# A change to a kernel

A Trainium2 kernel in raw Bass. Each change is traced through the code before it is run; then its result is given, and at the end why.

## The inputs

From the reference program:

~~~python
kernel_name = 'mk_flamingo_gated_d2_seqx_r8_eb2b2c'
~~~

The reference program's inputs, by name, type and shape:

~~~text
x: float32 [32, 128, 128]
ctx_1024: float32 [32, 77, 128]
mask_SxS2_bk1: bool [128, 77]
g_xattn: float32 [2]
g_ffn: float32 [2]
L0_xattn_w_q: float32 [128, 128]
L0_xattn_w_k: float32 [128, 128]
L0_xattn_w_v: float32 [128, 128]
L0_ffn_Wg: float32 [128, 8]
L0_ffn_W1: float32 [8, 128, 256]
L0_ffn_b1: float32 [8, 256]
L0_ffn_W2: float32 [8, 256, 128]
L0_ffn_b2: float32 [8, 128]
L1_xattn_wq: float32 [128, 128]
L1_xattn_bq: float32 [128]
L1_xattn_wk: float32 [128, 128]
L1_xattn_bk: float32 [128]
L1_xattn_wv: float32 [128, 128]
L1_xattn_bv: float32 [128]
L1_xattn_wo: float32 [128, 128]
L1_xattn_bo: float32 [128]
L1_ffn_W_gate_router: float32 [128, 8]
L1_ffn_expert_bias: float32 [8]
L1_ffn_Wg: float32 [8, 128, 96]
L1_ffn_Wu: float32 [8, 128, 96]
L1_ffn_Wd: float32 [8, 96, 128]
L1_ffn_Wg_s: float32 [128, 96]
L1_ffn_Wu_s: float32 [128, 96]
L1_ffn_Wd_s: float32 [96, 128]
~~~

## The kernel

This version passes the check below. Parts that the changes do not touch are left out, as marked.

~~~python
from contextlib import ExitStack
import concourse.bass as bass
from concourse import mybir
F32 = mybir.dt.float32
F32R = mybir.dt.float32r
BF16 = mybir.dt.bfloat16
F16 = mybir.dt.float16
U8 = mybir.dt.uint8
ALU = mybir.AluOpType
ACT = mybir.ActivationFunctionType
AX = mybir.AxisListType
P = 128
D = 128
NB = 32
TG = 4
NG = NB // TG
# ... lines 17 to 20 left out
E = 8
HC = 2
# ... lines 23 to 35 left out
class Group:
    def __init__(self, i, c):
        self.i, self.c, self.parity = i, c, c % 2
    def at(self, n, k):
        return n * self.c + k if self.i is None else self.i * (2 * n) + (n * self.c + k)
    def pair(self, n, k):
        return n * (self.c // 2) + k if self.i is None else self.i * n + (n * (self.c // 2) + k)
# ... lines 43 to 46 left out
    def cols(self, n):
        return bass.ds(self.at(n, 0), n)
def pipeline(eng, step):
    step(Group(None, 0), None, None)
    step(Group(None, 1), Group(None, 0), None)
    with eng.Fori(0, (NG - 2) // 2) as i:
        step(Group(i, 2), Group(i, 1), Group(i, 0))
        step(Group(i, 3), Group(i, 2), Group(i, 1))
    step(None, Group(None, NG - 1), Group(None, NG - 2))
    step(None, None, Group(None, NG - 1))
class Link:
    def __init__(self, eng, sem, g, n):
        self.eng, self.sem, self.g, self.n, self.k = eng, sem, g, n, 0
    def __call__(self, ins, wait=None):
# ... lines 61 to 69 left out
WIDTH = dict(wg0=P, b2=P, sel0=E * P, w1=E * HC * P, w2=E * HC * P, wq=NC4 * P, wg1=P, sel1=FC * P,
             wgu=2 * FC * P, wd=FC * P)
WCOL, NW = {}, 0
# ... lines 73 to 75 left out
WPIECE = NW // NG
assert WPIECE * NG == NW and WCOL["wg0"][1] <= WPIECE
def flamingo_kernel(nc, x, ctxT, mask, gates, ident_in, part_in, rank_in, weights, wq0, wk0, wv0T,
                    b1, bqs, wks, bks, wvT, bv, woT, bo, ebias, out):
# ... lines 80 to 83 left out
    def new_scope():
        if scope[0] is not ctx:
            scope[0].close()
        scope[0] = ExitStack()
    def sem(name):
        return ctx.enter_context(nc.semaphore(name))
    with ctx:
        psum = ctx.enter_context(nc.psum_tensor("psum", [P, 8, 512], F32))
        bank = [psum[:, i, :] for i in range(8)]
        x_all = sb("x_all", [P, NB, D])
        xh = sb("xh", [P, NG, GT], F32R)
        xl = sb("xl", [P, NG, GT], F32R)
        logits = sb("logits", [P, NB, E])
        sc_h = sb("sc_h", [P, NB, E], F32R)
        sc_l = sb("sc_l", [P, NB, E], F32R)
        ident = sb("ident", [P, P])
        ident_bf = sb("ident_bf", [P, P], BF16)
        part = sb("part", [P, 2])
        bqlo = sb("bqlo", [P, NC4])
        bklo = sb("bklo", [P, NC4])
        rank = sb("rank", [P, E])
        gate_in = sb("gate_in", [P, 4])
        tg = sb("tg", [P, 4])
        bias_hr = sb("bias_hr", [P, 1])
        zero_col = sb("zero_col", [P, 1])
        half_neg = sb("half_neg", [P, TG])
        w_wq0 = sb("w_wq0", [P, P])
        w_wk0 = sb("w_wk0", [P, P])
        w_m0 = sb("w_m0", [P, P])
        w_wv0 = sb("w_wv0", [P, P])
        b1s = sb("b1s", [P, E, HC])
        w_hi, w_lo = sb("w_hi", [P, NW], F32R), sb("w_lo", [P, NW], F32R)
        def wpart(name):
            c0, c1 = WCOL[name]
            return w_hi[:, c0:c1], w_lo[:, c0:c1]
# ... lines 119 to 130 left out
        bo_all = sb("bo_all", [1, P])
        ones_row = sb("ones_row", [1, P])
        eb1 = sb("eb1", [P, E])
        mask_u8 = sb("mask_u8", [P, S2], U8)
        mask_f = sb("mask_f", [P, SK])
        mask_bf = sb("mask_bf", [P, SK], BF16)
        some_key = sb("some_key", [P, 1])
        exp_scale = sb("exp_scale", [P, 1])
        ctxg = sb("ctxg", [P, 2, GK])
        stats = sb("stats", [P, 2, TG, 6])
        mv = sb("mv", [P, 2, TG, 2])
        vpe = sb("vpe", [P, 2, TG])
        rstd = sb("rstd", [P, 2, TG])
        xn = sb("xn", [P, 2, TG, D])
        lt_s = sb("lt_s", [P, 2, GT])
        ss = sb("ss", [P, 2, TG, P])
        st = sb("st", [P, 2, GT], F32R)
# ... lines 148 to 153 stand in the diff
        s_pool = sem("pool_chain")
        s_split = sem("weights_split")
        s_dvec = sem("dve_setup_chain")
        s_dve_setup = sem("dve_setup_done")
        s_tanh = sem("tanh_done")
        s_m0 = sem("m0_product")
        s_m0e = sem("m0_copied")
        s_out = [sem("out_stored0"), sem("out_stored1")]
        s_route = sem("routing_done")
# ... lines 163 to 171 stand in the diff
        block = ctx.enter_context(nc.Block())
        sp_parts, act_parts, dve_parts, pe_parts, pool_parts = [], [], [], [], []
        spare_v, spare_q = sb("spare_v", [1, 1]), sb("spare_q", [1, 1])
        def wait_apart(eng, s, value):
            eng.wait_ge(s, value)
            if isinstance(value, int):
                return
            if isinstance(eng, bass.BassVectorEngine):
                eng.memset(spare_v[:], 0.0)
            else:
                eng.tensor_tensor(spare_q[:], half_neg[0:1, 0:1], half_neg[0:1, 0:1], ALU.add)
        class LayerNorm:
            def __init__(self, name, t_bank, bufs, to_split=True, dst=None):
                self.bank, self.bufs, self.split, self.dst = t_bank, bufs, to_split, dst
                self.stats_ready = sem(f"{name}_stats_ready")
                self.rstd_ready = sem(f"{name}_rstd_ready")
                self.xn_ready = sem(f"{name}_xn_ready")
# ... lines 189 to 194 left out
            def dve_stats(self, v, g):
                st, m, _, _, _ = self.bufs
                p = g.parity
                link = Link(v, self.chain, g, 1)
                for t in range(TG):
                    ins = v.bn_stats(st[:, p, t, :], x_all[:, g.tile(t), :])
# ... lines 201 to 203 left out
                ins.then_inc(self.stats_ready, 1)
            def pool_rstd(self, q, g):
                _, m, ve, rs, _ = self.bufs
                p = g.parity
                wait_apart(q, self.stats_ready, g.at(1, 1))
# ... lines 209 to 211 left out
            def dve_norm(self, v, g):
                _, m, _, rs, xo = self.bufs
                p = g.parity
                v.wait_ge(self.rstd_ready, g.at(1, 1))
                for t in range(TG):
                    ins = v.tensor_scalar(xo[:, p, t, :], x_all[:, g.tile(t), :], m[:, p, t, 0:1],
                                          rs[:, p, t:t + 1], ALU.subtract, ALU.mult)
                ins.then_inc(self.xn_ready, 1)
            def pool_norm(self, q, g):
                _, m, _, rs, xo = self.bufs
                p = g.parity
                q.tensor_tensor(xo[:, p], x_all[:, g.tiles(), :],
                                m[:, p, :, 0:1].broadcast_to([P, TG, D]), ALU.subtract).then_inc(self.centred, 1)
# ... lines 225 to 228 left out
            def pe_transpose(self, pe, g):
                xo = self.bufs[4]
                pe.wait_ge(self.xn_ready, g.at(1, 1))
                for t in range(TG):
                    ins = pe.transpose(self.bank[:, t * P:(t + 1) * P], xo[:, g.parity, t, :], ident[:])
                ins.then_inc(self.t_ready, 1)
            def act_high(self, a, g):
                a.wait_ge(self.t_ready, g.at(1, 1))
                if self.split:
                    o = xh[:, g.cols(1), :]
                    a.activation(o, self.bank.rearrange("p (a c) -> p a c", a=1), ACT.Copy).then_inc(self.hi_done, 1)
                else:
                    a.activation(self.dst[:, g.parity, :], self.bank, ACT.Copy).then_inc(self.hi_done, 1)
            def dve_low(self, v, g):
                v.wait_ge(self.hi_done, g.at(1, 1))
                v.tensor_tensor(xl[:, g.cols(1), :], self.bank.rearrange("p (a c) -> p a c", a=1),
                                xh[:, g.cols(1), :].bitcast(F32), ALU.subtract).then_inc(self.lo_done, 1)
        class RouterLogits:
# ... lines 247 to 252 left out
            def pe_product(self, pe, g):
                pe.wait_ge(self.ln.lo_done, g.at(1, 1))
                h, l = xh[:, g.cols(1), :], xl[:, g.cols(1), :]
                o = self.lt_bank.rearrange("p (a c) -> p a c", a=1)
                pe.matmul(o, self.wh, h, start=True, stop=False)
                pe.matmul(o, self.wh, l, start=False, stop=False)
                pe.matmul(o, self.wl, h, start=False, stop=True).then_inc(self.lt_ready, 1)
            def act_copy(self, a, g):
                a.wait_ge(self.lt_ready, g.at(1, 1))
                a.activation(lt_s[:, g.parity, :], self.lt_bank, ACT.Copy).then_inc(self.lt_copied, 1)
            def pe_transpose(self, pe, g):
                pe.wait_ge(self.lt_copied, g.at(1, 1))
                for t in range(TG):
                    ins = pe.transpose(self.lg_bank[:, t * P:(t + 1) * P],
                                       lt_s[:, g.parity, t * P:(t + 1) * P], ident[:])
                ins.then_inc(self.lg_ready, 1)
            def dve_copy(self, v, g):
                v.wait_ge(self.lg_ready, g.at(1, 1))
                v.tensor_copy(logits[:, g.tiles(), :],
                              self.lg_bank.rearrange("p (t e) -> p t e", t=TG)[:, :, 0:E]).then_inc(self.lg_copied, 1)
        def product3(pe, o, wh, wl, h, l, start=True, stop=True):
# ... lines 274 to 300 stand in the diff
            link(v.tensor_copy(mask_f[:, 0:S2], mask_u8[:]))
            v.tensor_scalar(mask_bf[:], mask_f[:], MASK_FILL, None, ALU.mult)
            link(v.tensor_reduce(some_key[:], mask_f[:, 0:S2], AX.X, ALU.min))
# ... lines 304 to 332 stand in the diff
        vpe0, rstd0, xn0 = sb("vpe0", [P, 2, TG]), sb("rstd0", [P, 2, TG]), sb("xn0", [P, 2, TG, D])
        with_a = dict(
            xt=sb("a_xt", [P, 2, GT]), k0=sb("a_k0", [P, 2, GK]), v0=sb("a_v0", [S2, 2, GT]),
            sm=sb("a_sm", [P, 2, TG, S2]), pr=sb("a_pr", [P, 2, TG, S2]), mx=sb("a_mx", [P, 2, TG]),
            rs=sb("a_rs", [P, 2, TG]), ri=sb("a_ri", [P, 2, TG]), rg=sb("a_rg", [P, 2, TG]),
            pt=sb("a_pt", [S2, 2, GT]))
        A = with_a
        a_ctx = [sem("a_ctx_loaded0"), sem("a_ctx_loaded1")]
        a_k_ready, a_v_ready = sem("a_keys_ready"), sem("a_values_ready")
        a_k_done, a_v_done = sem("a_keys_copied"), sem("a_values_copied")
        a_s_ready, a_sub = sem("a_scores_ready"), sem("a_scores_shifted")
        a_exp = sem("a_exp_done")
        a_pt_ready, a_pt_done = sem("a_probs_transposed"), sem("a_probs_copied")
        a_o_ready, a_res = sem("a_out_ready"), sem("a_residual_done")
        a_ch1, a_ch2 = sem("a_chain_max"), sem("a_chain_sum")
        a_rg = sem("a_inverse_ready")
        ln0 = LayerNorm("a_ln0", bank[0], (stats0, mv0, vpe0, rstd0, xn0), to_split=False, dst=A["xt"])
        ln1 = LayerNorm("a_ln1", bank[6], (stats, mv, vpe, rstd, xn))
        lg0 = RouterLogits("a_router", ln1, wg0h, wg0l, bank[7], bank[6])
        def sp_a(sp):
            for g in range(NG):
# ... lines 354 to 359 stand in the diff
        sp_parts.append(sp_a)
        def pool_a(q):
            def step(a, m, t):
                if t:
                    ln1.pool_rstd(q, t)
                if a:
                    ln0.pool_rstd(q, a)
                    pool_split(q, a)
            pipeline(q, step)
        pool_parts.append(pool_a)
        def pe_a(pe):
            def step(a, m, t):
                if m:
                    p = m.parity
                    pe.wait_ge(ln0.hi_done, m.at(1, 1))
                    pe.wait_ge(a_k_done, m.at(1, 1))
                    if not (m.i is None and m.c == 0):
                        pe.wait_ge(a_sub, m.at(1, 0))
                    for b in range(TG):
                        ins = pe.matmul(bank[3][:, b * SK:(b + 1) * SK], A["xt"][:, p, b * P:(b + 1) * P],
                                        A["k0"][:, p, b * SK:(b + 1) * SK], start=True, stop=True)
                    ins.then_inc(a_s_ready, 1)
                if a:
                    p = a.parity
                    first = a.i is None and a.c == 0
                    pe.wait_ge(a_ctx[p], a.pair(16, 16))
                    if not first:
                        pe.wait_ge(a_k_done, a.at(1, 0))
                        pe.wait_ge(a_v_done, a.at(1, 0))
                        pe.wait_ge(ln0.hi_done, a.at(1, 0))
                    pe.matmul(bank[1][:, 0:GK], w_m0[:], ctxg[:, p, :], start=True, stop=True).then_inc(a_k_ready, 1)
                    for b in range(TG):
# ... lines 392 to 398 stand in the diff
                    if not (m.i is None and m.c == 0):
                        pe.wait_ge(a_pt_done, m.at(1, 0))
                    for b in range(TG):
                        ins = pe.transpose(bank[4][0:S2, b * P:(b + 1) * P], A["pr"][:, p, b, :], ident[:])
                    ins.then_inc(a_pt_ready, 1)
                if t:
                    ln1.pe_transpose(pe, t)
                if m:
                    p = m.parity
                    pe.wait_ge(a_pt_done, m.at(1, 1))
                    pe.wait_ge(a_v_done, m.at(1, 1))
                    if not (m.i is None and m.c == 0):
                        pe.wait_ge(a_res, m.at(1, 0))
                    for b in range(TG):
# ... lines 413 to 420 stand in the diff
        pe_parts.append(pe_a)
        def act_a(a_):
            def step(a, m, t):
                if a:
                    p = a.parity
                    a_.wait_ge(a_k_ready, a.at(1, 1))
# ... lines 427 to 433 stand in the diff
                    a_.activation(A["pr"][:, p, :, :], A["sm"][:, p, :, :], ACT.Exp,
# ... lines 435 to 449 stand in the diff
                    v.wait_ge(a_o_ready, t.at(1, 1))
                    for b in range(TG):
                        ins = v.scalar_tensor_tensor(
                            out=x_all[:, t.tile(b), :], in0=bank[5][:, b * P:(b + 1) * P].rearrange("p (a c) -> p a c", a=1),
                            scalar=A["rg"][:, p, b:b + 1], in1=x_all[:, t.tile(b), :], op0=ALU.mult, op1=ALU.add)
                    ins.then_inc(a_res, 1)
                    wait_apart(v, a_res, t.at(1, 1))
                    ln1.dve_stats(v, t)
                if m:
                    p = m.parity
                    v.wait_ge(a_s_ready, m.at(1, 1))
                    s = bank[3][:, 0:GK].rearrange("p (b k) -> p b k", b=TG)[:, :, 0:S2]
                    link = Link(v, a_ch1, m, 1)
                    link(v.tensor_reduce(A["mx"][:, p, :], s, AX.X, ALU.max))
# ... lines 464 to 469 stand in the diff
                if a:
                    if not (a.i is None and a.c < 2):
                        v.wait_ge(ln0.t_ready, a.at(1, -1))
                    ln0.dve_norm(v, a)
                if m:
                    p = m.parity
                    v.wait_ge(a_exp, m.at(1, 1))
# ... lines 477 to 482 stand in the diff
                    ln1.dve_low(v, t)
                    lg0.dve_copy(v, t)
            pipeline(v, step)
        dve_parts.append(dve_a)
        new_scope()
        rt = {n: sb(f"r_{n}", [P, NB, E]) for n in ("val", "pick", "tmp", "first", "second", "sig", "wt")}
        def dve_route(v, layer, base, exp_base, rt, r1):
            k = [base]
            def link(ins):
                k[0] += 1
                ins.then_inc(s_rchain, 1)
                v.wait_ge(s_rchain, k[0])
            def bc(t):
                return t[:].unsqueeze(2).broadcast_to([P, NB, E])
            rankb = rank[:].unsqueeze(1).broadcast_to([P, NB, E])
            def pick(values, best, onehot):
                link(v.tensor_reduce(best[:], values, AX.X, ALU.max))
# ... lines 500 to 505 left out
            else:
# ... lines 507 to 509 left out
                link(v.tensor_tensor(rt["val"][:], rt["sig"][:],
                                     eb1[:].unsqueeze(1).broadcast_to([P, NB, E]), ALU.add))
                values = rt["val"][:]
            pick(values, r1["m"], rt["first"][:])
            link(v.scalar_tensor_tensor(out=rt["wt"][:], in0=rt["first"][:], scalar=TAKEN, in1=values,
                                        op0=ALU.mult, op1=ALU.add))
            pick(rt["wt"][:], r1["m2"], rt["second"][:])
            if layer == 0:
                link(v.tensor_tensor(r1["d"][:], r1["m2"][:], r1["m"][:], ALU.subtract))
# ... lines 519 to 521 left out
                link(v.reciprocal(r1["w1"][:], r1["m"][:]))
                link(v.tensor_tensor(r1["w2"][:], r1["e"][:], r1["w1"][:], ALU.mult))
                link(v.tensor_tensor(rt["pick"][:], rt["first"][:], bc(r1["w1"]), ALU.mult))
                link(v.tensor_tensor(rt["tmp"][:], rt["second"][:], bc(r1["w2"]), ALU.mult))
                link(v.tensor_tensor(rt["wt"][:], rt["pick"][:], rt["tmp"][:], ALU.add))
            else:
                link(v.tensor_tensor(rt["pick"][:], rt["first"][:], rt["second"][:], ALU.add))
                link(v.tensor_tensor(rt["tmp"][:], rt["pick"][:], rt["sig"][:], ALU.mult))
                link(v.tensor_reduce(r1["d"][:], rt["tmp"][:], AX.X, ALU.add))
                link(v.tensor_scalar(r1["m"][:], r1["d"][:], EPS_ROUTE, None, ALU.add))
                link(v.reciprocal(r1["w1"][:], r1["m"][:]))
                link(v.tensor_tensor(rt["wt"][:], rt["tmp"][:], bc(r1["w1"]), ALU.mult))
            gate = tg[:, 2 + layer:3 + layer]
            link(v.tensor_scalar(rt["pick"][:], rt["wt"][:], gate, None, ALU.mult))
            link(v.tensor_copy(sc_h[:], rt["pick"][:]))
            v.tensor_tensor(sc_l[:], rt["pick"][:], sc_h[:].bitcast(F32), ALU.subtract).then_inc(s_route, 1)
            v.wait_ge(s_route, 1 + layer)
# ... lines 539 to 544 stand in the diff
        def act_route0(a):
            a.wait_ge(s_ract, 1)
            a.activation(r1["e"][:], r1["d"][:], ACT.Exp, bias=zero_col[:, 0:1]).then_inc(s_re, 1)
        act_parts.append(act_route0)
        B = dict(hr=sb("b_hr", [P, 2, HC, GT]), hs=sb("b_hs", [P, 2, HC, GT]),
                 hh=sb("b_hh", [P, 2, HC, GT], F32R), hl=sb("b_hl", [P, 2, HC, GT], F32R),
                 y=sb("b_y", [P, 2, GT]))
        class ExpertPass:
            def __init__(self, name, n, y):
                self.n, self.y = n, y
                self.ss_ready = sem(f"{name}_weights_placed")
                self.ss_chain = sem(f"{name}_weights_chain")
                self.st_ready = sem(f"{name}_weights_transposed")
                self.st_done = sem(f"{name}_weights_copied")
                self.z_ready = sem(f"{name}_hidden_ready")
                self.z_read = sem(f"{name}_hidden_read")
                self.bc_ready = sem(f"{name}_spread_ready")
# ... lines 562 to 568 left out
            def first(self, g):
                return g.i is None and g.c == 0
            def before(self, eng, s, g, k, back):
                if g.i is None and self.n * g.c + k - back < 0:
# ... lines 573 to 576 left out
            def dve_place(self, v, a):
                p = a.parity
                if not (a.i is None and a.c < 2):
# ... lines 580 to 582 left out
            def pe_place(self, pe, a, misc):
                pe.wait_ge(self.ss_ready, a.at(1, 1))
                for b in range(TG):
                    ins = pe.transpose(misc[:, b * P:(b + 1) * P], ss[:, a.parity, b, :], ident[:])
                ins.then_inc(self.st_ready, 1)
            def act_place(self, a_, a, misc):
                a_.wait_ge(self.st_ready, a.at(1, 1))
                a_.activation(st[:, a.parity, :], misc, ACT.Copy).then_inc(self.st_done, 1)
            def act_high(self, a_, g, k):
                self.before(a_, self.scaled, g, k, 0)
                self.before(a_, self.used, g, k, 2)
                q = (self.n * g.c + k) % 2
                a_.activation(*self.high(q), ACT.Copy).then_inc(self.hi_done, 1)
            def dve_low(self, v, g, k):
# ... lines 597 to 599 left out
                v.tensor_tensor(o, i0, i1, ALU.subtract).then_inc(self.lo_done, 1)
            def act_y(self, a_, t, ybank):
                a_.wait_ge(self.used, t.at(self.n, self.n))
                a_.activation(self.y[:, t.parity, :], ybank, ACT.Copy).then_inc(self.y_done, 1)
            def pe_y(self, pe, t, misc):
                pe.wait_ge(self.y_done, t.at(1, 1))
                for b in range(TG):
                    ins = pe.transpose(misc[:, b * P:(b + 1) * P], self.y[:, t.parity, b * P:(b + 1) * P], ident[:])
                ins.then_inc(self.yt_ready, 1)
            def dve_residual(self, v, t, misc):
                v.wait_ge(self.yt_ready, t.at(1, 1))
                xt = x_all[:, t.tiles(), :]
                v.tensor_tensor(xt, misc.rearrange("p (b c) -> p b c", b=TG), xt, ALU.add).then_inc(self.res, 1)
                wait_apart(v, self.res, t.at(1, 1))
        Z, SBC, Y, MISC = [bank[0:2], bank[2:4]], [bank[4], bank[5]], bank[6], bank[7]
        xb = ExpertPass("b", E, B["y"])
        Bb = B
        xb.high = lambda q: (Bb["hh"][:, q, :, :], Bb["hs"][:, q, :, :])
        xb.low = lambda q: (Bb["hl"][:, q, :, :], Bb["hs"][:, q, :, :], Bb["hh"][:, q, :, :].bitcast(F32))
        ln2 = LayerNorm("b_ln", MISC, (stats, mv, vpe, rstd, xn))
# ... lines 620 to 625 stand in the diff
                q = e % 2
                h, l = xh[:, g.cols(1), :], xl[:, g.cols(1), :]
                xb.before(pe, xb.z_read, g, e, 2)
                for c in range(HC):
                    o = Z[q][c].rearrange("p (a c) -> p a c", a=1)
                    ins = product3(pe, o, w1s(w1h, e, c), w1s(w1l, e, c), h, l)
                ins.then_inc(xb.z_ready, 1)
                if e == 0:
                    pe.wait_ge(xb.st_done, g.at(1, 1))
                xb.before(pe, xb.scaled, g, e, 2)
                pe.matmul(SBC[q], sel0[:, e, :], st[:, g.parity, :], start=True, stop=True).then_inc(xb.bc_ready, 1)
            def down(g, e):
                q = e % 2
                if e == 0:
                    if not xb.first(g):
                        pe.wait_ge(xb.y_done, g.at(1, 0))
                    pe.matmul(Y, b2h, st[:, g.parity, :], start=True, stop=False)
                    pe.matmul(Y, b2l, st[:, g.parity, :], start=False, stop=False)
# ... lines 644 to 650 left out
            def y_back(a, t):
                if a:
                    pe.wait_ge(xb.st_done, a.at(1, 1))
                elif not xb.first(t):
                    pe.wait_ge(ln2.lo_done, t.at(1, 0))
                xb.pe_y(pe, t, MISC)
            def step(a, m, t):
                for e in range(E if m else LAG):
                    if m:
                        up(m, e)
                    g, k = xb.prev(m, t, e, LAG)
                    if g:
                        down(g, k)
                    if m and e == 1 and a:
                        place(a)
                    if m and e == 4 and t:
                        y_back(a, t)
                    if m and e == 7 and t:
                        ln2.pe_transpose(pe, t)
                if not m:
                    if a:
                        place(a)
                    if t:
                        y_back(a, t)
                        ln2.pe_transpose(pe, t)
# ... lines 676 to 681 stand in the diff
                xb.before(a_, xb.scaled, g, e, 2)
                for c in range(HC):
                    ins = a_.activation(Bb["hr"][:, q, c, :], Z[q][c], ACT.Relu, bias=b1s[:, e, c:c + 1])
                ins.then_inc(xb.z_read, 1)
            def step(a, m, t):
                if m:
                    for e in range(E):
                        if e == LAG and t:
                            xb.act_y(a_, t, Y)
                        relu(m, e)
                        g, k = xb.prev(m, t, e)
                        if g:
                            xb.act_high(a_, g, k)
                        if e == 2 and a:
                            xb.act_place(a_, a, MISC)
                        if e == 7 and t:
                            ln2.act_high(a_, t)
                else:
                    if t:
                        xb.act_high(a_, t, E - 1)
                        xb.act_y(a_, t, Y)
                    if a:
                        xb.act_place(a_, a, MISC)
                    if t:
                        ln2.act_high(a_, t)
# ... lines 707 to 712 stand in the diff
                q = e % 2
                xb.before(v, xb.z_read, g, e, 0)
                xb.before(v, xb.bc_ready, g, e, 0)
                xb.before(v, xb.lo_done, g, e, 2)
                v.tensor_tensor(Bb["hs"][:, q, :, :], Bb["hr"][:, q, :, :],
                                SBC[q].unsqueeze(1).broadcast_to([P, HC, GT]), ALU.mult).then_inc(xb.scaled, 1)
            def low(g, k):
                xb.before(v, xb.used, g, k, 2)
                xb.dve_low(v, g, k)
            def step(a, m, t):
                if m:
                    for e in range(E):
                        scale(m, e)
                        g, k = xb.prev(m, t, e)
                        if g:
                            low(g, k)
                        if e == 0 and a:
# ... lines 730 to 747 left out
        dve_parts.append(dve_b)
# ... lines 749 to 753 left out
        pool_parts.append(pool_b)
# ... lines 755 to 759 left out
        qs = w_hi[:, w1_0:w1_1].rearrange("p (a c t) -> p a c t", a=2, c=NC4)
        ks = w_lo[:, w1_0:w1_0 + 2 * NC4 * GK].rearrange("p (a c b k) -> p a c b k", a=2, c=NC4, b=TG)
# ... lines 762 to 774 left out
        on = sb("c_on", [P, TG, D])
# ... lines 776 to 787 left out
        M1 = bank[6]
        MU = [bank[5], bank[7]]
        ln3 = LayerNorm("c_ln", M1, (stats, mv, vpe, rstd, xn))
        lg1 = RouterLogits("c_router", ln3, wg1h, wg1l, M1, M1)
        def before(eng, s, n, g, k, back=0, wait=None):
            if g.i is None and n * g.c + k - back < 0:
# ... lines 794 to 800 left out
        def sp_c(sp):
            def place_keys(g, b):
                for j in range(HQ):
                    r = slice(4 * DH * j, 4 * DH * (j + 1))
                    sp.dma_start(kb[r, b % 2, :, j, :].bitcast(F32),
                                 ks[r, g.parity, :, b, :].bitcast(F32)).then_inc(kb_placed[b % 2], 16)
            def step(a, m, t):
                if m:
                    for b in range(1, TG):
                        before(sp, s1_ready, NHALF, m, 2 * b + 1, 4)
                        place_keys(m, b)
                if a:
                    if m:
                        before(sp, s1_sub, NHALF, m, 5)
                    else:
                        before(sp, u_read, NU, a, NU - 1)
                    place_keys(a, 0)
            sp.wait_ge(kb_zero, 2)
            pipeline(sp, step)
        sp_parts.append(sp_c)
        def pe_c(pe):
            def prepare(a, u):
                p = a.parity
# ... lines 824 to 827 left out
                if u < NC4:
                    w = slice(u * P, (u + 1) * P)
                    ins = product3(pe, o.rearrange("p (a c) -> p a c", a=1), wqh[:, w], wql[:, w],
                                   xh[:, a.cols(1), :], xl[:, a.cols(1), :])
                else:
                    if u == NC4:
                        pe.wait_ge(c_ctx[p], a.pair(16, 16))
# ... lines 835 to 837 left out
            def prepare_values(a):
                before(pe, u_read, NU, a, NU - 2)
                for b in range(TG):
                    ins = pe.matmul(MU[0][0:S2, b * D:(b + 1) * D], ctxg[:, a.parity, b * SK:b * SK + S2], wv1[:],
                                    start=True, stop=True)
                ins.then_inc(v_ready, 1)
            def scores(m, h):
# ... lines 845 to 850 left out
                for k in range(2):
                    c = (h % 2) * 2 + k
                    o = bank[k][:, 0:GK]
                    pe.matmul(o, ident_bf[:], mask_bf[:].unsqueeze(1).broadcast_to([P, HQ, SK]), start=True, stop=False)
                    ins = pe.matmul(o, qs[:, m.parity, c, b * P:(b + 1) * P],
                                    kb[:, b % 2, c, :, :].rearrange("p j k -> p (j k)"), start=False, stop=True)
                ins.then_inc(s1_ready, 1)
            def transpose(g, q):
# ... lines 859 to 861 left out
                for j in range(HQ):
                    ins = pe.transpose(bank[2 + q % 2][0:S2, j * P:(j + 1) * P],
                                       pf1[:, h % 2, (q % 2) * HQ + j, :], ident[:])
                ins.then_inc(t1_ready, 1)
            def values(g, q):
# ... lines 867 to 872 left out
                for j in range(HQ):
                    h = c * HQ + j
                    o = bank[4][:, h * 3 * VW:(h + 1) * 3 * VW]
                    vv = v3[:, g.parity, b, h, :, :].rearrange("p s d -> p (s d)")
# ... lines 877 to 879 left out
            def turn_out(t):
                pe.wait_ge(o_done, t.at(TG, TG))
                for b in range(TG):
                    ins = pe.transpose(M1[:, b * P:(b + 1) * P], on[:, b, :], ident[:])
# ... lines 884 to 891 left out
            def step(a, m, t):
                for i in range(NQ):
# ... lines 894 to 911 left out
                    if t and i == 11:
                        ln3.pe_transpose(pe, t)
                    if t and i == 13:
                        lg1.pe_product(pe, t)
                    if t and i == 14:
                        lg1.pe_transpose(pe, t)
            pe.wait_ge(ln2.lo_done, NG)
            pipeline(pe, step)
        pe_parts.append(pe_c)
        def act_c(a_):
            def load_context(a):
                if a.i is None and a.c < 2:
                    a_.wait_ge(a_v_ready, NG)
                before(a_, v_ready, 1, a, 0, 2)
                a_.dma_start(ctxg[:, a.parity, :], ctxT[:, a.cols(GK)]).then_inc(c_ctx[a.parity], 16)
            def prepare(a, u):
# ... lines 928 to 930 left out
                a_.activation(lowpart[:, u % 2, 0:w], MU[u % 2][:, 0:w], ACT.Identity, bias=blo[:, c:c + 1],
                              scale=part[:, k:k + 1]).then_inc(u_act, 1)
            def prepare_values(a):
                before(a_, v_ready, 1, a, 0)
                before(a_, v_split, 1, a, 0, 1)
                a_.activation(vf[:], MU[0][0:S2, :], ACT.Copy).then_inc(v_copied, 1)
            def high(g, q):
                before(a_, t1_ready, NQ, g, q)
                before(a_, pv_used, NQ, g, q, NC4)
                a_.activation(ph[:, q % NC4, :], bank[2 + q % 2][0:S2, :], ACT.Copy).then_inc(hi_done, 1)
# ... lines 941 to 945 left out
            def step(a, m, t):
                if a:
                    load_context(a)
                for i in range(NQ):
                    if m and i % 2 == 1:
                        exp(m, i // 2)
                    if t and i == 6:
                        a_.wait_ge(ot_ready, t.at(1, 1))
                        a_.activation(ot[:], M1, ACT.Copy).then_inc(ot_done, 1)
# ... lines 955 to 961 left out
                    if t and i == 11:
                        ln3.act_high(a_, t)
# ... lines 964 to 966 left out
        act_parts.append(act_c)
        def dve_c(v):
            def prepare(a, u):
                p, o = a.parity, MU[u % 2]
                lp = lowpart[:, u % 2, :].bitcast(F32)
                before(v, u_act, NU, a, u)
                if u < NC4:
                    v.scalar_tensor_tensor(out=qs[:, p, u, :], in0=o, scalar=bq1[:, u:u + 1], in1=lp,
                                           op0=ALU.add, op1=ALU.subtract).then_inc(u_read, 1)
                else:
                    c = u - NC4
                    v.scalar_tensor_tensor(out=ks[:, p, c, :, :].rearrange("p b k -> p (b k)"), in0=o[:, 0:GK],
                                           scalar=bk1[:, c:c + 1], in1=lp[:, 0:GK],
                                           op0=ALU.add, op1=ALU.subtract).then_inc(u_read, 1)
            def shift(m, h):
# ... lines 982 to 987 left out
                v.tensor_tensor(sm1[:, h % 2, :, :].rearrange("p (k j) s -> p k j s", k=2), s,
                                mm.unsqueeze(3).broadcast_to([P, 2, HQ, S2]), ALU.subtract).then_inc(s1_sub, 1)
            def low(g, q):
                before(v, hi_done, NQ, g, q)
                before(v, pv_used, NQ, g, q, NC4)
                v.tensor_tensor(pl_[:, q % NC4, :], bank[2 + q % 2][0:S2, :], ph[:, q % NC4, :],
                                ALU.subtract).then_inc(lo_done, 1)
            def combine(g, b):
                before(v, pv_used, NQ, g, NC4 * b + NC4 - 1)
                v.tensor_reduce(o10[:], bank[4][:, 0:NH * 3 * VW].rearrange("p (h s d) -> p h d s", h=NH, s=3),
# ... lines 998 to 1003 left out
            def residual(t):
                v.wait_ge(wo_ready, t.at(1, 1))
                xt = x_all[:, t.tiles(), :].rearrange("p b d -> p (b d)")
                v.scalar_tensor_tensor(out=xt, in0=M1, scalar=tg[:, 1:2], in1=xt,
# ... lines 1008 to 1029 left out
        dve_parts.append(dve_c)
        def pool_c(q_):
            q_.wait_ge(ln2.lo_done, NG)
# ... lines 1033 to 1037 left out
            def split_values(a):
                before(q_, v_copied, 1, a, 0)
                p = a.parity
# ... lines 1041 to 1047 left out
                link(q_.tensor_tensor(heads(vr), heads(vf), split(0), ALU.subtract), wait_apart)
                link(q_.tensor_copy(split(1), heads(vr)))
                link(q_.tensor_tensor(heads(vr2), heads(vr), split(1), ALU.subtract), wait_apart)
# ... lines 1051 to 1059 left out
        pool_parts.append(pool_c)
        new_scope()
        rt = {n: sb(f"r1_{n}_all", [P, NB, E]) for n in ("val", "pick", "tmp", "first", "second", "sig", "wt")}
# ... lines 1063 to 1070 left out
        def act_route1(a):
            a.wait_ge(lg1.lg_copied, NG)
            a.activation(rt["wt"][:], logits[:], ACT.Exp, bias=zero_col[:, 0:1], scale=-1.0).then_inc(s_re, 1)
        act_parts.append(act_route1)
        def dve_route1(v):
            dve_route(v, 1, links_used[0], 1, rt, r1)
        dve_parts.append(dve_route1)
        def gus(w, k, c):
            return w[:, (k * FC + c) * P:(k * FC + c + 1) * P]
        def pe_d(pe):
            pe.wait_ge(ln3.lo_done, NG)
            def up(g, e):
                q = (FC * g.c + e) % 2
                h, l = xh[:, g.cols(1), :], xl[:, g.cols(1), :]
# ... lines 1085 to 1092 left out
                pe.matmul(SBC[q], sel1[:, e, :], st[:, g.parity, :], start=True, stop=True).then_inc(xd.bc_ready, 1)
            def down(g, e):
                q = (FC * g.c + e) % 2
                if e == 0 and not xd.first(g):
# ... lines 1097 to 1102 left out
            def y_back(a, t):
                if a:
                    pe.wait_ge(xd.st_done, a.at(1, 1))
                elif not xd.first(t):
# ... lines 1107 to 1125 left out
        pe_parts.append(pe_d)
        def act_d(a_):
# ... lines 1128 to 1132 left out
            def step(a, m, t):
                if m:
                    for e in range(FC):
# ... lines 1136 to 1139 left out
                        if g:
                            xd.act_high(a_, g, k)
                        if e == 2 and a:
                            xd.act_place(a_, a, MISC)
                else:
                    if t:
                        xd.act_high(a_, t, FC - 1)
# ... lines 1147 to 1150 left out
        act_parts.append(act_d)
        def dve_d(v):
            v.tensor_copy(sg_gate_h[:], tg[:, 3:4]).then_inc(xd.ss_chain, 1)
            v.wait_ge(xd.ss_chain, 1)
            v.tensor_tensor(sg_gate_l[:], tg[:, 3:4], sg_gate_h[:].bitcast(F32), ALU.subtract).then_inc(xd.ss_chain, 1)
# ... lines 1156 to 1192 left out
        dve_parts.append(dve_d)
        def sp_d(sp):
            ov = out.rearrange("b p d -> p b d")
            with sp.Fori(0, NG // 2) as i:
                for c in range(2):
                    g = Group(i, c)
                    sp.wait_ge(xd.res, g.at(1, 1))
                    sp.dma_start(ov[:, g.tiles(), :], x_all[:, g.tiles(), :]).then_inc(s_out[c], 16)
            for c in range(2):
                sp.wait_ge(s_out[c], 16 * (NG // 2))
        sp_parts.append(sp_d)
        scope[0].close()
        @block.sync
        def _(sp):
            for f in sp_parts:
                f(sp)
# ... lines 1209 to 1213 left out
        def _(a):
            for f in act_parts:
                f(a)
        @block.vector
        def _(v):
            for f in dve_parts:
                f(v)
        @block.tensor
        def _(pe):
            for f in pe_parts:
                f(pe)
_OUT_SHAPE = (NB, P, D)
def kernel(**inputs):
# ... lines 1227 to 1231 left out
    ctxT = z(D, NB, SK)
    ctxT[:, :, :S2] = a["ctx_1024"].transpose(2, 0, 1)
    gates = np.broadcast_to(np.concatenate([a["g_xattn"], a["g_ffn"]])[None, :], (P, 4))
# ... lines 1235 to 1257 left out
    part = {
# ... lines 1259 to 1273 left out
    part["sel0"], part["sel1"] = sel0.reshape(P, -1), sel1.reshape(P, -1)
# ... lines 1275 to 1278 left out
    rank = np.broadcast_to(np.arange(E, 0, -1).astype(np.float32)[None, :], (P, E))
    arrays = dict(
        x=a["x"], ctxT=ctxT.reshape(D, -1), mask=a["mask_SxS2_bk1"], gates=gates, ident_in=np.eye(P, dtype=np.float32),
        part_in=lows, rank_in=rank, weights=np.concatenate([part[n] for n in WIDTH], 1),
        wq0=a["L0_xattn_w_q"], wk0=a["L0_xattn_w_k"], wv0T=a["L0_xattn_w_v"].T,
        b1=a["L0_ffn_b1"].reshape(E, HC, P).transpose(2, 0, 1),
# ... lines 1285 to 1298 left out
~~~

## The check

Each version is built for the chip and then run in the instruction-level simulator with its race detector on. The run must end, and the outputs must be finite and agree with the reference within bounds. A version can fail by a data race, a semaphore race, a deadlock, NaN or inf, wrong values, a read of memory that it has not written, or a refusal by the build. The simulator fills memory that was never written with NaN and refuses most reads of bytes that still belong to an earlier tile.

## Change 1, to the kernel above

~~~diff
--- before.py
+++ after.py
@@ -148,6 +148,7 @@
         sg_gate_h, sg_gate_l = sb("sg_gate_h", [P, 1], F32R), sb("sg_gate_l", [P, 1], F32R)
         r1 = {n: sb(f"r1_{n}", [P, NB]) for n in ("m", "m2", "c", "d", "e", "w1", "w2")}
         s_x = [sem(f"x_loaded{i}") for i in range(2)]
+        s_first = sem("first_weights_loaded")
         s_small = sem("small_weights_loaded")
         s_dma = [sem("weights_staged0"), sem("weights_staged1")]
         s_split_hi = sem("weights_high_done")
@@ -163,9 +164,11 @@
         s_rchain = sem("routing_chain")
         s_re = sem("routing_exp")
         s_ract = sem("routing_act")
+        first = [
+            (w_wq0[:], wq0), (w_wk0[:], wk0), (w_wv0[:], wv0T), (gate_in[:], gates), (ident[:], ident_in),
+        ]
         small = [
-            (ident[:], ident_in), (part[:], part_in), (rank[:], rank_in), (gate_in[:], gates),
-            (w_wq0[:], wq0), (w_wk0[:], wk0), (w_wv0[:], wv0T), (b1s[:], b1),
+            (part[:], part_in), (rank[:], rank_in), (b1s[:], b1),
             (wk1[:], wks), (bq1[:], bqs), (bk1[:], bks), (wv1[:], wvT), (bv1[:], bv), (wo1[:], woT),
             (bo1[:], bo), (eb1[:], ebias), (mask_u8[:], mask),
         ]
@@ -274,27 +277,41 @@
             pe.matmul(o, wh, h, start=start, stop=False)
             pe.matmul(o, wh, l, start=False, stop=False)
             return pe.matmul(o, wl, h, start=False, stop=stop)
+        def sp_x(sp, g):
+            xv = x.rearrange("b p d -> p b d")
+            sp.dma_start(x_all[:, g * TG:(g + 1) * TG, :], xv[:, g * TG:(g + 1) * TG, :]).then_inc(s_x[g % 2], 16)
         def sp_setup(sp):
-            xv = x.rearrange("b p d -> p b d")
-            half = NB // 2
-            sp.dma_start(x_all[:, 0:half, :], xv[:, 0:half, :]).then_inc(s_x[0], 16)
-            for n, (dst, src) in enumerate(small):
-                sp.dma_start(dst, src).then_inc(s_small, 16)
-            sp.dma_start(x_all[:, half:NB, :], xv[:, half:NB, :]).then_inc(s_x[1], 16)
+            for dst, src in first:
+                sp.dma_start(dst, src).then_inc(s_first, 16)
+            sp_x(sp, 0)
         sp_parts.append(sp_setup)
         def pool_setup(q):
             q.memset(half_neg[:], -0.5).then_inc(s_pool, 1)
             q.wait_ge(s_pool, 1)
         pool_parts.append(pool_setup)
         def dve_setup(v):
-            k = [0]
+            v.memset(zero_col[:], 0.0).then_inc(s_dvec, 1)
+        dve_parts.append(dve_setup)
+        def act_setup(a):
+            a.wait_ge(s_first, 16 * len(first))
+            a.activation(tg[:], gate_in[:], ACT.Tanh).then_inc(s_tanh, 1)
+            a.wait_ge(s_m0, 1)
+            a.activation(w_m0[:], bank[0][:, 0:P], ACT.Copy).then_inc(s_m0e, 1)
+            a.wait_ge(s_dvec, 1)
+        act_parts.append(act_setup)
+        def pe_setup(pe):
+            pe.wait_ge(s_first, 16 * len(first))
+            pe.matmul(bank[0][:, 0:P], w_wk0[:], w_wq0[:], start=True, stop=True).then_inc(s_m0, 1)
+            pe.wait_ge(s_m0e, 1)
+        pe_parts.append(pe_setup)
+        def dve_setup_late(v):
+            k = [1]
             def link(ins):
                 k[0] += 1
                 ins.then_inc(s_dvec, 1)
                 v.wait_ge(s_dvec, k[0])
             v.memset(bias_hr[:], HALF_RANGE)
             v.memset(mask_f[:, S2:SK], 0.0)
-            v.memset(zero_col[:], 0.0)
             link(v.memset(ones_row[:], 1.0))
             v.wait_ge(s_small, 16 * len(small))
             v.tensor_copy(ident_bf[:], ident[:])
@@ -304,29 +321,23 @@
             link(v.tensor_scalar(exp_scale[:], some_key[:], -float(DH) ** -0.5, float(DH) ** -0.5, ALU.mult, ALU.add))
             v.tensor_scalar(bqlo[:], bq1[:], part[:, 0:1], None, ALU.mult)
             v.tensor_scalar(bklo[:], bk1[:], part[:, 1:2], None, ALU.mult).then_inc(s_dve_setup, 1)
-        dve_parts.append(dve_setup)
-        def act_setup(a):
-            a.wait_ge(s_small, 16 * len(small))
-            a.activation(tg[:], gate_in[:], ACT.Tanh).then_inc(s_tanh, 1)
-            a.wait_ge(s_m0, 1)
-            a.activation(w_m0[:], bank[0][:, 0:P], ACT.Copy).then_inc(s_m0e, 1)
+        def act_setup_late(a):
             a.wait_ge(s_m0, 2)
             a.activation(bo_all[:], bank[1][0:1, 0:P], ACT.Copy).then_inc(s_m0e, 1)
-        act_parts.append(act_setup)
-        def pe_setup(pe):
-            pe.wait_ge(s_small, 16 * len(small))
-            pe.matmul(bank[0][:, 0:P], w_wk0[:], w_wq0[:], start=True, stop=True).then_inc(s_m0, 1)
+        def pe_setup_late(pe):
             pe.wait_ge(s_dve_setup, 1)
+            pe.wait_ge(a_k_done, NG)
             pe.matmul(bank[1][0:1, 0:P], bv1[:], wo1[:], start=True, stop=False)
             pe.matmul(bank[1][0:1, 0:P], ones_row[:, 0:1], bo1[:], start=False, stop=True).then_inc(s_m0, 1)
             pe.wait_ge(s_m0e, 2)
-        pe_parts.append(pe_setup)
+        def act_split(a_, a):
+            a_.wait_ge(s_dma[a.parity], a.pair(16, 16))
+            a_.activation(w_hi[:, a.cols(WPIECE)], stage[:, a.parity, :], ACT.Copy).then_inc(s_split_hi, 1)
         def pool_split(q, a):
-            raw, cols = stage[:, a.parity, :], a.cols(WPIECE)
-            wait_apart(q, s_dma[a.parity], a.pair(16, 16))
-            q.tensor_copy(w_hi[:, cols], raw).then_inc(s_split_hi, 1)
             q.wait_ge(s_split_hi, a.at(1, 1))
-            q.tensor_tensor(w_lo[:, cols], raw, w_hi[:, cols].bitcast(F32), ALU.subtract).then_inc(s_split, 1)
+            cols = a.cols(WPIECE)
+            q.tensor_tensor(w_lo[:, cols], stage[:, a.parity, :], w_hi[:, cols].bitcast(F32),
+                            ALU.subtract).then_inc(s_split, 1)
         new_scope()
         stage = sb("stage", [P, 2, WPIECE])
         stats0, mv0 = sb("stats0", [P, 2, TG, 6]), sb("mv0", [P, 2, TG, 2])
@@ -354,6 +365,13 @@
                 if g >= 2:
                     sp.wait_ge(a_v_ready, g - 1)
                 sp.dma_start(ctxg[:, g % 2, :], ctxT[:, g * GK:(g + 1) * GK]).then_inc(a_ctx[g % 2], 16)
+                if g + 1 < NG:
+                    if g >= 1:
+                        sp.wait_ge(ln0.stats_ready, g)
+                    sp_x(sp, g + 1)
+                if g == 2:
+                    for dst, src in small:
+                        sp.dma_start(dst, src).then_inc(s_small, 16)
                 if g >= 2:
                     sp.wait_ge(s_split, g - 1)
                 sp.dma_start(stage[:, g % 2, :], weights[:, g * WPIECE:(g + 1) * WPIECE]).then_inc(s_dma[g % 2], 16)
@@ -392,7 +410,6 @@
                         ins = pe.matmul(bank[2][0:S2, b * P:(b + 1) * P], ctxg[:, p, b * SK:b * SK + S2],
                                         w_wv0[:], start=True, stop=True)
                     ins.then_inc(a_v_ready, 1)
-                    ln0.pe_transpose(pe, a)
                 if m:
                     p = m.parity
                     pe.wait_ge(a_exp, m.at(1, 1))
@@ -413,8 +430,11 @@
                         ins = pe.matmul(bank[5][:, b * P:(b + 1) * P], A["pt"][:, p, b * P:(b + 1) * P],
                                         A["v0"][:, p, b * P:(b + 1) * P], start=True, stop=True)
                     ins.then_inc(a_o_ready, 1)
+                if a:
+                    ln0.pe_transpose(pe, a)
                 if t:
-                    pe.wait_ge(s_split, t.at(1, 1))
+                    if t.i is None and t.c == 0:
+                        pe.wait_ge(s_split, 1)
                     lg0.pe_product(pe, t)
                     lg0.pe_transpose(pe, t)
             pipeline(pe, step)
@@ -427,7 +447,6 @@
                     a_.activation(A["k0"][:, p, :], bank[1][:, 0:GK], ACT.Copy).then_inc(a_k_done, 1)
                     a_.wait_ge(a_v_ready, a.at(1, 1))
                     a_.activation(A["v0"][:, p, :], bank[2][0:S2, :], ACT.Copy).then_inc(a_v_done, 1)
-                    ln0.act_high(a_, a)
                 if m:
                     p = m.parity
                     a_.wait_ge(a_sub, m.at(1, 1))
@@ -435,15 +454,17 @@
                                   bias=zero_col[:, 0:1], scale=float(D) ** -0.5).then_inc(a_exp, 1)
                     a_.wait_ge(a_pt_ready, m.at(1, 1))
                     a_.activation(A["pt"][:, p, :], bank[4][0:S2, :], ACT.Copy).then_inc(a_pt_done, 1)
+                if a:
+                    act_split(a_, a)
                 if t:
                     ln1.act_high(a_, t)
+                if a:
+                    ln0.act_high(a_, a)
+                if t:
                     lg0.act_copy(a_, t)
             pipeline(a_, step)
         act_parts.append(act_a)
         def dve_a(v):
-            v.wait_ge(s_x[0], 16)
-            v.wait_ge(s_x[1], 16)
-            v.wait_ge(s_tanh, 1)
             def step(a, m, t):
                 if t:
                     p = t.parity
@@ -464,6 +485,7 @@
                     v.tensor_tensor(A["sm"][:, p, :, :], s,
                                     A["mx"][:, p, :].unsqueeze(2).broadcast_to([P, TG, S2]), ALU.subtract).then_inc(a_sub, 1)
                 if a:
+                    wait_apart(v, s_x[a.parity], a.pair(16, 16))
                     ln0.dve_stats(v, a)
                 if t:
                     ln1.dve_norm(v, t)
@@ -477,6 +499,8 @@
                     link = Link(v, a_ch2, m, 2)
                     link(v.tensor_reduce(A["rs"][:, p, :], A["pr"][:, p, :, :], AX.X, ALU.add))
                     link(v.reciprocal(A["ri"][:, p, :], A["rs"][:, p, :]))
+                    if m.i is None and m.c == 0:
+                        v.wait_ge(s_tanh, 1)
                     v.tensor_scalar(A["rg"][:, p, :], A["ri"][:, p, :], tg[:, 0:1], None, ALU.mult).then_inc(a_rg, 1)
                     v.wait_ge(a_rg, m.at(1, 1))
                 if t:
@@ -539,6 +563,7 @@
             return k[0]
         links_used, rt_b = [0], rt
         def dve_route0(v):
+            v.wait_ge(s_small, 16 * len(small))
             v.wait_ge(lg0.lg_copied, NG)
             links_used[0] = dve_route(v, 0, 0, 0, rt_b, r1)
         dve_parts.append(dve_route0)
@@ -620,6 +645,7 @@
         def w1s(w, e, c):
             return w[:, (e * HC + c) * P:(e * HC + c + 1) * P]
         def pe_b(pe):
+            pe_setup_late(pe)
             pe.wait_ge(s_split, NG)
             pe.wait_ge(ln1.lo_done, NG)
             def up(g, e):
@@ -676,6 +702,7 @@
             pipeline(pe, step)
         pe_parts.append(pe_b)
         def act_b(a_):
+            act_setup_late(a_)
             def relu(g, e):
                 q = e % 2
                 xb.before(a_, xb.z_ready, g, e, 0)
@@ -707,6 +734,7 @@
             pipeline(a_, step)
         act_parts.append(act_b)
         def dve_b(v):
+            dve_setup_late(v)
             v.memset(ss[:], 0.0).then_inc(xb.ss_chain, 1)
             v.wait_ge(xb.ss_chain, 1)
             def scale(g, e):
~~~

### Trace

1. Hunks in order.
 - New `s_first`. `small` is cut to 12 entries, and `first` holds 5 (wq0, wk0, wv0T, gates, ident).
 - `sp_x` loads x per group on `s_x[g % 2]`. `sp_setup` issues `first` and x group 0.
 - Setup is split into early and late parts on DVE, ACT and PE. This touches `s_dvec`, `s_m0`, `s_m0e`, `s_dve_setup`, bank 0 and bank 1.
 - The high half of the weight split moves from Pool to ACT (`act_split`: `s_dma`, `s_split_hi`, `stage`, `w_hi`).
 - `sp_a` gains x loads, a `ln0.stats_ready` wait, and `small` at g == 2.
 - `pe_a`: `ln0.pe_transpose` moves later, and the `s_split` wait happens only for t = 0.
 - `act_a`: `act_split` is added and `ln0.act_high` moves later.
 - `dve_a`: the initial waits are removed, a per-group `s_x` wait is added, and `s_tanh` is waited in the first m.
 - `dve_route0` waits `s_small`. `pe_b`, `act_b` and `dve_b` call the late setups.

2. `s_first`: 5 DMAs give 80, and ACT and PE wait for `16 * len(first)` = 80. The tanh reads `gate_in`, the product reads `w_wk0`/`w_wq0`, and later `w_wv0` and `ident` are read by PE. All five are in `first`. The `first` assigned inside `pe_a`'s `step` is local there. Closed.

3. Bank 0: the product goes to `bank[0][:, 0:P]`, ACT copies it and raises `s_m0e` to 1, and `pe.wait_ge(s_m0e, 1)` stands before phase A. `w_m0` is therefore ready and bank 0 is free for the first ln0 transpose.

4. `zero_col`: DVE memset raises `s_dvec` to 1 and ACT waits 1 before any Exp. In the late part `k = [1]`, so the link on `ones_row` raises to 2 and waits 2. The count matches, and the unlinked memsets before it complete earlier on the FIFO.

5. Does x loading let one DMA's increments meet another's wait? x0 and x2 use `s_x[0]`; x1 and x3 use `s_x[1]`. DVE waits `a.pair(16, 16)`: group 0 gives 16, group 1 gives 16 on the other semaphore, group 2 (i=0, c=2) gives 32, group 4 (i=1, c=2) gives 48, group 7 (c=7, no... i=2, c=3) gives 2*16+16+16 = 64. Four DMAs on each semaphore give 64. Before x(g+1), SP waits `ln0.stats_ready` >= g, so groups 0..g-1 have stats, and group g-1 is the previous user of that semaphore. For g = 1, x2 waits until x0 was consumed. Only one DMA per semaphore is in flight. The Trainium skill's DMA page warns of exactly this sharing, and this wait closes it.

6. `stage` and `s_dma`. SP issues stage g after `s_split` >= g-1, so Pool has finished piece g-2. Pool's subtraction waited `s_split_hi`, so ACT's read of the same slot was over as well. ACT waits `s_dma[parity]` >= `pair(16,16)`, and Pool inherits this through `s_split_hi`. `w_hi` is F32R and is written by an ACT Copy, the form `xh` already uses; SBUF to SBUF is legal for ScalarE, and WPIECE columns match on both sides.

7. Deadlock in phase A? Step s has a = s, m = s-1, t = s-2.
 - Step 0: SP issues ctx0, x1, stage0. DVE does stats 0, Pool rstd 0, DVE norm, PE k, v and the transpose. ACT does k0, v0, split 0, high 0, and Pool does split 0.
 - Step 1: SP needs stats_ready 1 for x2 and then sends stage1. ACT's order is k, v, exp(0), pt(0), split(1), high(1). PE does scores(0), k/v(1), prob transposes, out(0), ln0 transpose(1). DVE issues a_sub(0), stats(1), norm(1), then the sums.
 - Step 2: stage2 needs a_v_ready 1, stats_ready 2 and s_split 1, all from steps 0 and 1. The `small` DMAs wait on nothing else.

8. Middle step 4: stage4 needs stats_ready 4 (group 3, step 3) and s_split 3 (piece 2, step 2). Stats 3 depends on PE scores(2) and residual(1), neither on stage4. PE `ln1.pe_transpose(2)` needs DVE norm(2), which needs Pool rstd(2), which is queued behind split(3). Split(3) needs ACT's step 3 through pt(2), which PE's step 3 gives without ln1. ACT `ln1.act_high` sits after `act_split(4)`, whose inputs are older. PE's ln0 transpose(4) needs DVE `ln0.dve_norm`, which stands before DVE's wait on `a_exp`. No cycle.

9. Last steps 8 and 9: a is None, so no split and no ln0. At g = 7 SP skips x and stage7 waits s_split 6. Nothing is left over.

10. Moved ln0 transpose: bank 0 is rewritten after `ln0.hi_done` >= a, waited at the head of the a block, so ACT has read group a-1. `xn0` is protected by `ln0.t_ready` at `a.at(1, -1)`. `A["xt"]` slot reuse: scores(a-2) precede k_ready(a), which ACT waits for. `scores(m)` still waits hi_done. Closed.

11. The per-t `s_split` wait is gone. Product operands: `wg0` lies in piece 0 (`WCOL["wg0"][1] <= WPIECE`), and `s_split` >= 1 covers both halves.

12. That wait also fenced scope reuse: `new_scope()` lets `rt` take the bytes of `stage`, and `dve_route0` writes `rt` after `lg_copied` NG. Formerly this implied `s_split` 8. Can Pool still be reading stage piece 7? Pool issues split(7) in step 7, then `ln1.pool_rstd` for 6 and 7 in steps 8 and 9. DVE's `ln1.dve_norm` waits `rstd_ready` 8. The Trainium skill's PSUM page calls the GpSimd queue strict FIFO, and the GPSIMD page has each core start N+1 after its share of N and completion need all eight, so rstd(7) complete means split(7) complete. ACT's read of piece 7 precedes ln1 high(7), which DVE waited for through `hi_done`. Closed.

13. Who reads the late data? `rank`: `dve_route0` waits `s_small` = 192 for 12 DMAs. `tg[:, 0:1]`: `v.wait_ge(s_tanh, 1)` stands before the first use, and later uses follow it. `ident` on DVE for `ident_bf`: loaded under `s_first`, which DVE never waits on directly, but `s_tanh` comes from ACT after its `s_first` wait. `b1s` on ACT: `act_setup_late` waits `s_m0` 2, behind PE's `s_dve_setup`, behind DVE's `s_small`. `bv1`, `wo1` and `bo1` on PE take the same route. `bias_hr`'s reader is in left-out lines; ACT and PE are both held at the head of phase B until it is written.

14. Bank 1 in `pe_setup_late`: `a_k_done` >= 8 means ACT has read the last keys. The row product goes in, ACT copies and raises `s_m0e` to 2, and PE waits 2 before `Z[0][1]` uses the bank. Order of parts: DVE route0 then late; ACT route0 then late (`s_m0` 2); PE late waits DVE only. DVE late waits only `s_small` and itself, so no cycle.

15. Legality: `wait_apart` is used before `bn_stats` on the new dynamic wait, and Pool keeps its plain wait before `tensor_tensor`. No SBUF growth, and one more semaphore.

16. Step 5's group 7 value stands at 64 (i=2, c=3). No fault was found. The riskiest access is the `rt` write over `stage`, closed by `rstd_ready` 8 behind split(7) on Pool's FIFO. The next is the `s_x` sharing, closed by `sp.wait_ge(ln0.stats_ready, g)`. The forecast is that the version passes.

Verdict before the run: it passes the check (chance of passing: 84 in 100).

### Result

The version passed the check.

## Why change 1 passed

A near version failed with a semaphore race:

~~~text
SemaphoreRace: DVE (I-1736) waits for semaphore $100 x_loaded0 >= 16, which can be met by SP (I-57) (incremented it to 16) and also by SP (I-62) (incremented it to 32): on hardware the wait may pass after either.
~~~

From that version to this one:

~~~diff
--- before.py
+++ after.py
@@ -367,4 +367,6 @@
                 sp.dma_start(ctxg[:, g % 2, :], ctxT[:, g * GK:(g + 1) * GK]).then_inc(a_ctx[g % 2], 16)
                 if g + 1 < NG:
+                    if g >= 1:
+                        sp.wait_ge(ln0.stats_ready, g)
                     sp_x(sp, g + 1)
                 if g == 2:
~~~

The easiest place to break is the x load. Eight groups now share two semaphores through `s_x[g % 2]`, and DVE waits for them one group at a time with `wait_apart(v, s_x[a.parity], a.pair(16, 16))`. Group 0 waits for 16 and group 2 for 32, both on `x_loaded0`.

In `sp_a`, x2 is issued at g = 1, where `if g >= 2` skips the wait on `a_v_ready`. Only `sp.wait_ge(ln0.stats_ready, g)` holds it back. The increment to 1 follows DVE's wait for x0, so x0 has landed and its wait has passed before x2 starts. In general x(g+1) shares its semaphore with x(g-1), and `stats_ready >= g` covers groups 0 to g-1.

The near version lacks those two lines. Its message says that the wait `x_loaded0 >= 16` can be met by SP I-57 (to 16) and by SP I-62 (to 32); `sp_x` issues x0 first and x2 second on `s_x[0]`, so these are x0 and x2.

The deciding rule is in the message and in the Trainium skill's DMA page: with two DMAs in flight on one semaphore, early engine completions of the second can fill the count before the first has fully landed.

The trace in hindsight. The forecast was right. Step 5 decided it: it computed the waits 16, 32, 48 and 64 and closed the sharing with `stats_ready >= g`, the very line that the near version lacks. One clause of step 14 is false: "PE late waits DVE only". `pe_setup_late` also waits for ACT, through `a_k_done` at NG and `s_m0e` at 2. There is still no cycle, since `a_k_done` comes from phase A and `act_setup_late` waits only for `s_m0` at 2, which PE raises before it waits for `s_m0e`. Step 12's account of `rt` over `stage` agrees with the pass, through split(7) ahead of rstd(7) on Pool and `rstd_ready` 8. The result also settles, for the checker, the doubts about phase A deadlock (steps 7 and 8) and the bank 1 handover (step 14). Step 12 relies on the left-out body of `pool_rstd`, and step 13 leaves the reader of `bias_hr` to left-out lines. Nothing was run on a chip.

To carry over. When one bulk DMA is split into per-group DMAs that alternate over two semaphores, and the consumer waits for them one group at a time, check that each issue comes after the consumer's wait on the previous DMA of the same semaphore, or after that DMA's completion. Check the first reuse separately, since guards such as `if g >= 2` may skip it.
